# A change to a kernel

A Trainium2 kernel in raw Bass. Each change is traced through the code before it is run; then its result is given, and at the end why.

## The inputs

From the reference program:

~~~python
kernel_name = 'mk_lm_tower_d2_tok_ids512_r4_9b88ed'
~~~

The reference program's inputs, by name, type and shape:

~~~text
x: int32 [4, 512]
L0_tok_token_emb: float32 [128, 128]
L0_tok_time_lin_w: float32 [64]
L0_tok_time_lin_b: float32 [64]
L0_tok_time_w: float32 [64]
L0_tok_time_b: float32 [64]
L0_tok_vel_w1: float32 [64]
L0_tok_vel_b1: float32 [64]
L0_tok_vel_w2: float32 [128, 64]
L0_tok_vel_b2: float32 [128]
L0_tok_vel_ln_g: float32 [128]
L0_tok_vel_ln_b: float32 [128]
L0_tok_dur_lin_w: float32 [64]
L0_tok_dur_lin_b: float32 [64]
L0_tok_dur_w: float32 [64]
L0_tok_dur_b: float32 [64]
L0_attn_Wq: float32 [1024, 128]
L0_attn_Wk: float32 [1024, 128]
L0_attn_Wv: float32 [1024, 128]
L0_attn_Wu: float32 [128, 1024]
L0_ffn_gfc1_w: float32 [128, 128]
L0_ffn_gfc1_b: float32 [128]
L0_ffn_gfc2_w: float32 [8, 128]
L0_ffn_gfc2_b: float32 [8]
L0_ffn_W1: float32 [512, 128]
L0_ffn_b1: float32 [512]
L0_ffn_W2: float32 [128, 512]
L0_ffn_b2: float32 [128]
L0_ffn_ln_g: float32 [128]
L0_ffn_ln_b: float32 [128]
L0_ffn_tv_W1: float32 [8, 512, 128]
L0_ffn_tv_b1: float32 [8, 512]
L0_ffn_tv_W2: float32 [8, 128, 512]
L0_ffn_tv_b2: float32 [8, 128]
L0_ffn_tv_ln_g: float32 [8, 128]
L0_ffn_tv_ln_b: float32 [8, 128]
L1_attn_w_q: float32 [128, 512]
L1_attn_w_k: float32 [128, 512]
L1_attn_w_v: float32 [128, 512]
L1_attn_w_out: float32 [512, 128]
L1_attn_b_out: float32 [128]
L1_ffn_w1: float32 [64, 128, 256]
L1_ffn_b1: float32 [64, 256]
L1_ffn_w2: float32 [64, 256, 128]
L1_ffn_b2: float32 [64, 128]
L1_ffn_router_w: float32 [128, 64]
L1_ffn_router_b: float32 [64]
~~~

## The kernel

This version passes the check below. Parts that the changes do not touch are left out, as marked.

~~~python
import math
import concourse.bass as bass
from concourse import mybir
from contextlib import ExitStack
F32 = mybir.dt.float32
F32R = mybir.dt.float32r
BF16 = mybir.dt.bfloat16
I32 = mybir.dt.int32
ALU = mybir.AluOpType
ACT = mybir.ActivationFunctionType
AX = mybir.AxisListType
B, S, D = 4, 512, 128
T = B * S
NC = T // 512
H = 8
DH1 = 64
F0 = 512
E0 = 8
E, HF, TOPK = 64, 256, 42
DROP = E - TOPK
PADS = -DROP % 8
VC = 6
LN_EPS = 1e-5
LAG = 3
P0 = 4 * F0 // 2 + 5
C_ID, C_ONES, C_MASK = 0, 128, 256
C_IDX, C_POS, C_POW, C_INC, C_VN, C_TN = 384, 390, 392, 424, 456, 496
C_ALL = 498
R_LW, R_LB, R_W, R_B, R_B2, R_G, R_BETA, R_ALL = 0, 128, 256, 384, 512, 640, 768, 896
K_VW1, K_VB1, K_GB1, K_LNG, K_LNB, K_TVG, K_TVB, K_BOUT, K_ALL = 0, 1, 2, 3, 4, 5, 13, 21, 22
def vocabulary_tower(nc, tok, consts, rows, cols, emb, vel_w2t, a0, gfc1t, gfc2t, gfc2b, ffn, a1, rw, rb, ew, eb2,
                     comb_dram, out):
    ctx = ExitStack()
    with ctx:
        def sb(name, shape, dt):
            return ctx.enter_context(nc.sbuf_tensor(name, shape, dt))
        def sem(name):
            return ctx.enter_context(nc.semaphore(name))
        HT = sb("residual", [128, T], F32)
        XN = sb("normed", [128, T], F32)
        XHI = sb("normed_hi", [128, T], F32R)
        XLO = sb("normed_lo", [128, T], F32R)
        CS = sb("constants", [128, C_ALL], F32)
        RW_ = sb("row_params", [128, R_ALL], F32)
        CP = sb("col_params", [128, K_ALL], F32)
        V2T = sb("vel_w2t", [64, 128], F32)
        IDB = sb("ident_bf16", [128, 128], BF16)
        MKB = sb("mask_bf16", [128, 128], BF16)
        FA = sb("arena_f32", [128, 21568], F32)
        RA = sb("arena_f32r", [128, 17408], F32R)
        SM = sb("small", [128, 256], F32)
        def fa(at, n):
            return FA[:, at:at + n]
        def ra(at, n):
            return RA[:, at:at + n]
        ident = CS[:, C_ID:C_ID + 128]
        mean_w = CS[:, C_ONES:C_ONES + 128]
        mask = CS[:, C_MASK:C_MASK + 128]
        SQ = [fa(512 * i, 512) for i in range(2)]
        STD = [fa(1024 + 512 * i, 512) for i in range(2)]
        TOKI = fa(2048, 2048).bitcast(I32)
        TOKF = fa(4096, 2048)
        TAB = fa(19501, 768)
        PH = fa(20269, 384)
        KQ = fa(20653, 384)
        VE = fa(21037, 128)
        VH = fa(21165, 40)
        VSQ = fa(21205, 128)
        THI, TLO = ra(0, 768), ra(768, 768)
        OH = [ra(11264 + 2048 * i, 2048) for i in range(2)]
        PB = [fa(2048 + 2048 * i, 2048).rearrange("p (i t) -> p i t", i=4) for i in range(2)]
        WL = fa(6144, 4096).rearrange("p (w c) -> p w c", w=4)
        XTM = ra(0, 4096)
        MN = ra(4096, 4096)
        XTB = ra(8192, 1024)
        QHI = [ra(11264 + 1024 * i, 512) for i in range(2)]
        QLO = [ra(11776 + 1024 * i, 512) for i in range(2)]
        PTHI = [ra(13312 + 1024 * i, 512) for i in range(2)]
        PTLO = [ra(13824 + 1024 * i, 512) for i in range(2)]
        OHI = [ra(15360 + 1024 * i, 512) for i in range(2)]
        OLO = [ra(15872 + 1024 * i, 512) for i in range(2)]
        NMAX = SM[:, 0:8]
        DEN = SM[:, 8:16]
        RDEN = SM[:, 16:24]
        TV = fa(10240, 9 * P0).rearrange("p (e c) -> p e c", e=9)
        WM = [fa(2048 + P0 * i, P0) for i in range(2)]
        H1F = [fa(4106 + 512 * i, 512) for i in range(2)]
        RES = [fa(19501 + 512 * i, 512) for i in range(2)]
# ... lines 89 to 91 left out
        GMB = fa(20669, 128)
        G1HI, G1LO = ra(0, 128), ra(128, 128)
        WSP = [ra(11264 + 2048 * i, 2048) for i in range(2)]
        H1HI = [ra(15360 + 1024 * i, 512) for i in range(2)]
        H1LO = [ra(15872 + 1024 * i, 512) for i in range(2)]
        GS = SM[:, 24:28]
        G = SM[:, 32:64].rearrange("p (b e) -> p b e", b=B)
        LNG, LNB = SM[:, 64:65], SM[:, 65:66]
        WRAW = [fa(6144 + 514 * i, 514) for i in range(2)]
        HG = [fa(2048 + 1024 * i, 1024) for i in range(4)]
        CB = [fa(10240 + 2048 * i, 2048) for i in range(2)]
        CT = FA[0:E, 14336:14336 + T]
        LG = fa(16384, 1024).rearrange("p (c e) -> p c e", c=16)
        PR = fa(17408, 1024).rearrange("p (c e) -> p c e", c=16)
        CW = fa(18432, 1024).rearrange("p (c e) -> p c e", c=16)
        KP = fa(19456, 1024).rearrange("p (c e) -> p c e", c=16)
        LW = fa(20480, 16 * (E + PADS)).rearrange("p (c e) -> p c e", c=16)
        RWT = fa(9220, E)
        RBT = fa(9284, E)
        EB2 = FA[0:E, 9348:9348 + 128]
        HHI = [ra(1024 * i, 1024) for i in range(2)]
        HLO = [ra(2048 + 1024 * i, 1024) for i in range(2)]
        WHI = [ra(4096 + 1024 * i, 512) for i in range(2)]
        WLO = [ra(4608 + 1024 * i, 512) for i in range(2)]
        V8 = SM[:, 72:80]
        RS16 = SM[:, 80:96]
        MX16 = SM[:, 96:112]
        RP16 = SM[:, 112:128]
        D16 = SM[:, 128:144]
        EPS = SM[:, 144:145]
        ONE = CS[:, C_POW:C_POW + 1]
        TN = CS[:, C_TN:C_TN + 2]
        O1, O2, SEM_, SEMC = SM[:, 148:149], SM[:, 149:150], SM[:, 150:151], SM[:, 151:152]
        VM, VV, VS, VR = SM[:, 152:153], SM[:, 153:154], SM[:, 154:155], SM[:, 155:156]
        TVS, T8 = SM[:, 156:158], SM[:, 160:168]
        PS = ctx.enter_context(nc.psum_tensor("banks", [128, 8 * 512], F32))
        def bank(i, n=1):
            return PS[:, 512 * i:512 * (i + n)]
        ld = {k: sem("ld_" + k) for k in ("tok", "const", "rows", "a0", "a1", "ffn", "moe")}
        dve_seq = sem("dve_seq")
        names = """tok_split onehot onehot_used tab_phase tab_sin vel_gelu vel_e vel_sq vel_std emb_tab emb_mm emb_out
            bf_ready eps_ready
            ln_mean ln_xc ln_sq ln_var ln_std ln_out ln_src x_hi x_lo
            xt_mm xt_hi xt_lo mn_mm mn_hi mn_lo
            rden p_pool zero_banks xtb_hi xtb_lo q_mm q_hi q_lo s_mm nmax exp p_done pt_mm pt_hi pt_lo av o_hi o_lo y_mm y_add
            gate_w gate_mm gate_sum gate_bc gate_g gate_done mod w_hi w_lo h1_mm h1_act h1_hi h1_lo y0_mm res0 lnp
            ffn_out logit_mm router dist probs pair comb comb_t comb_s comb_out seed
            wsplit h_mm gelu scaled hh hl down final out_done""".split()
        s = {k: sem(k) for k in names}
        wld = [sem(f"ld_expert{i}") for i in range(2)]
        cbd = [sem(f"ld_comb{i}") for i in range(2)]
        block = ctx.enter_context(nc.Block())
        def three(pe, o, w_hi, w_lo, x_hi, x_lo, start, stop, **kw):
            pe.matmul(o, w_hi, x_hi, start=start, stop=False, **kw)
            pe.matmul(o, w_hi, x_lo, start=False, stop=False, **kw)
            return pe.matmul(o, w_lo, x_hi, start=False, stop=stop, **kw)
        def bchunk(t, c):
            return t[:, 512 * c:512 * (c + 1)]
        ORDER = [[3, 2, 1, 0], [0, 1, 2, 3]]
        SBANK = [0, 1, 2, 5]
        def seen(layer, c):
            return 128 * (c + 1) if layer == 0 else 512
        def first_query(layer, j):
            return 128 * j if layer == 0 else 0
        @block.sync
        def _(sp):
            sp.dma_start(TOKI, tok.partition_broadcast(128)).then_inc(ld["tok"], 16)
            sp.dma_start(CS[:, :], consts).then_inc(ld["const"], 16)
            sp.dma_start(CP[:, :], cols).then_inc(ld["rows"], 16)
            sp.dma_start(RW_[:, :], rows.partition_broadcast(128)).then_inc(ld["rows"], 16)
            sp.dma_start(TAB[:, 0:128], emb).then_inc(ld["rows"], 16)
            sp.dma_start(V2T[:, :], vel_w2t).then_inc(ld["rows"], 16)
            sp.dma_start(WL, a0).then_inc(ld["a0"], 16)
            sp.dma_start(TV, ffn.rearrange("e p c -> p e c")).then_inc(ld["ffn"], 16)
            sp.wait_ge(s["emb_out"], 4)
            sp.dma_start(GF1, gfc1t).then_inc(ld["ffn"], 16)
            sp.dma_start(GF2, gfc2t).then_inc(ld["ffn"], 16)
            sp.dma_start(GF2B, gfc2b.partition_broadcast(128)).then_inc(ld["ffn"], 16)
            sp.wait_ge(s["mn_lo"], H)
            sp.wait_ge(s["mn_hi"], H)
            sp.dma_start(WL[0:DH1], a1).then_inc(ld["a1"], 16)
            sp.wait_ge(s["mn_lo"], 2 * H)
            sp.wait_ge(s["mn_hi"], 2 * H)
            sp.dma_start(RWT, rw).then_inc(ld["moe"], 16)
            sp.dma_start(RBT, rb.partition_broadcast(128)).then_inc(ld["moe"], 16)
            sp.dma_start(EB2, eb2).then_inc(ld["moe"], 16)
            sp.wait_ge(s["comb_s"], 4)
            sp.dma_start(comb_dram, CT).then_inc(s["comb_out"], 16)
            sp.wait_ge(s["comb_out"], 16)
            def expert(e, i):
                if not isinstance(e, int):
                    sp.wait_ge(s["gelu"], 4 * (e - 1))
                sp.dma_start(WRAW[i], ew[bass.ds(e, 1), :, :].rearrange("o p c -> (o p) c")).then_inc(wld[i], 16)
                if not isinstance(e, int):
                    sp.wait_ge(s["scaled"], 4 * (e - 1))
                sp.dma_start(CB[i], comb_dram[bass.ds(e, 1), :].rearrange("o t -> (o t)").partition_broadcast(128))\
                    .then_inc(cbd[i], 16)
            expert(0, 0)
            expert(1, 1)
            with sp.Fori(1, E // 2) as pair:
                expert(2 * pair, 0)
                expert(2 * pair + 1, 1)
            sp.wait_ge(s["final"], NC)
            sp.dma_start(out, HT[:, :]).then_inc(s["out_done"], 16)
            sp.wait_ge(s["out_done"], 16)
        @block.gpsimd
        def _(pool):
            def split_x(norm, n):
                for c in range(NC):
                    pool.wait_ge(s["ln_out"], NC * norm + c + 1)
                    nc.gpsimd.tensor_copy(bchunk(XHI, c), bchunk(XN, c)).then_inc(s["x_hi"], 1)
                    pool.wait_ge(s["x_hi"], NC * n + c + 1)
                    nc.gpsimd.tensor_tensor(bchunk(XLO, c), bchunk(XN, c), bchunk(XHI, c).bitcast(F32), ALU.subtract)\
                        .then_inc(s["x_lo"], 1)
            def attention(layer):
                w = [seen(layer, c) for c in ORDER[layer]]
                with pool.Fori(0, B) as b:
                    for h in range(H):
                        for c in range(3):
                            i = h % 2
                            pool.wait_ge(s["rden"], 4 * (H * B * layer + H * b + h) + c + 1)
                            nc.gpsimd.tensor_tensor(PB[i][:, c, 0:w[c]], PB[i][:, c, 0:w[c]],
                                                    RDEN[:, 4 * i + c:4 * i + c + 1].to_broadcast([128, w[c]]),
                                                    ALU.mult).then_inc(s["p_pool"], 1)
            split_x(0, 0)
            attention(0)
            split_x(1, 1)
            for m in range(4 * B):
                pool.wait_ge(s["h1_act"], m + 1)
                if m >= 2:
                    pool.wait_ge(s["y0_mm"], m - 1)
                nc.gpsimd.tensor_copy(H1HI[m % 2], H1F[m % 2]).then_inc(s["h1_hi"], 1)
                pool.wait_ge(s["h1_hi"], m + 1)
                nc.gpsimd.tensor_tensor(H1LO[m % 2], H1F[m % 2], H1HI[m % 2].bitcast(F32), ALU.subtract)\
                    .then_inc(s["h1_lo"], 1)
            split_x(3, 2)
            attention(1)
            split_x(4, 3)
            def split_weights(e, i):
                pool.wait_ge(wld[i], 8 * (e - i) + 16)
                nc.gpsimd.tensor_tensor(WHI[i], WRAW[i][:, 0:512], ONE.to_broadcast([128, 512]), ALU.mult)\
                    .then_inc(s["pair"], 1)
                pool.wait_ge(s["pair"], e + 1)
                nc.gpsimd.tensor_tensor(WLO[i], WRAW[i][:, 0:512], WHI[i].bitcast(F32), ALU.subtract)\
                    .then_inc(s["wsplit"], 1)
            for e in range(2):
                split_weights(e, e)
            with pool.Fori(1, E // 2) as pair:
                for i in range(2):
                    pool.wait_ge(s["down"], 4 * (2 * pair + i) - 4)
                    split_weights(2 * pair + i, i)
        @block.scalar
        def _(act):
            A = nc.scalar.activation
# ... lines 246 to 250 left out
            tab = TAB.rearrange("p (k d) -> p k d", k=VC)
            A(tab[:, 1:5, 64:128], PH[:, 0:256].rearrange("p (k d) -> p k d", k=4), ACT.Sin).then_inc(s["tab_sin"], 1)
            A(tab[:, 5, :], PH[:, 256:384], ACT.Sin).then_inc(s["tab_sin"], 1)
            act.wait_ge(s["vel_sq"], 1)
            act.wait_ge(s["eps_ready"], 1)
            A(VS[0:40], VV[0:40], ACT.Sqrt, bias=EPS[0:40]).then_inc(s["vel_std"], 1)
            for c in range(NC):
                act.wait_ge(s["emb_mm"], c + 1)
                A(bchunk(HT, c), bank(c), ACT.Copy).then_inc(s["emb_out"], 1)
            def norm(n):
                def square(c):
                    g = NC * n + c
                    act.wait_ge(s["ln_xc"], g + 1)
                    if g >= 2:
                        act.wait_ge(s["ln_var"], g - 1)
                    A(SQ[c % 2], bchunk(XN, c), ACT.Square).then_inc(s["ln_sq"], 1)
                def root(c):
                    g = NC * n + c
                    act.wait_ge(s["ln_var"], g + 1)
                    if g >= 2:
                        act.wait_ge(s["ln_out"], g - 1)
                    A(STD[c % 2], bank(2 + c % 2), ACT.Sqrt, bias=EPS).then_inc(s["ln_std"], 1)
                square(0)
                for c in range(NC):
                    if c + 1 < NC:
                        square(c + 1)
                    root(c)
            def tokens_out(layer):
                for c in range(NC):
                    act.wait_ge(s["xt_mm"], NC * layer + c + 1)
                    A(XTM[:, 1024 * c:1024 * c + 512], bank(4 + c), ACT.Copy).then_inc(s["xt_hi"], 1)
            def head_matrices(layer):
                scale = 1 / math.sqrt(D) if layer == 0 else 1 / math.sqrt(DH1)
                for h in range(H):
                    act.wait_ge(s["mn_mm"], H * layer + h + 1)
                    A(MN[:, 512 * h:512 * h + 128], bank(h % 4)[:, 0:128], ACT.Copy, scale=scale)
                    A(MN[:, 512 * h + 256:512 * h + 384], bank(h % 4)[:, 128:256], ACT.Copy).then_inc(s["mn_hi"], 1)
            def attention(layer):
                w = [seen(layer, c) for c in ORDER[layer]]
                lo = [first_query(layer, j) for j in ORDER[layer]]
                def query(n, i):
                    act.wait_ge(s["q_mm"], n)
                    A(QHI[i], bank(0), ACT.Copy).then_inc(s["q_hi"], 1)
                query((H * B + 1) * layer + 1, 0)
                def step(b, h, first, second):
                    i, v = h % 2, H * b + h
                    one, two = H * B * layer + v, (H * B + 1) * layer + v
                    def part(j):
                        act.wait_ge(s["pt_mm"], 4 * two + j + 1)
                        if j >= 2:
                            act.wait_ge(s["av"], 4 * two + j - 1)
                        A(PTHI[j % 2][:, lo[j]:512], bank(3 + j % 2)[:, lo[j]:512], ACT.Copy).then_inc(s["pt_hi"], 1)
                    def exps(c):
                        act.wait_ge(s["nmax"], 4 * one + c + 1)
                        A(PB[i][:, c, 0:w[c]], bank(SBANK[c])[:, 0:w[c]], ACT.Exp, bias=NMAX[:, 4 * i + c:4 * i + c + 1],
                          accum_out=DEN[:, 4 * i + c:4 * i + c + 1]).then_inc(s["exp"], 1)
                    if second:
                        part(0)
                        part(1)
                    if first:
                        exps(0)
                        exps(1)
                    if second:
                        part(2)
                    if first:
                        exps(2)
                    if second:
                        part(3)
                    if first:
                        query(two + 2, 1 - i)
                        exps(3)
                    if second:
                        act.wait_ge(s["av"], 4 * two + 4)
                        A(OHI[1 - i], bank(6), ACT.Copy).then_inc(s["o_hi"], 1)
                    if first and h == 0:
                        A(XTB[:, 0:512], XTM.bitcast(F32)[:, bass.ds(1024 * b, 512)], ACT.Copy).then_inc(s["xtb_hi"], 1)
                with act.Fori(0, B) as b:
                    for h in range(H):
                        step(b, h, True, True)
                step(B, 0, False, True)
                step(B, 1, False, False)
            norm(0)
            head_matrices(0)
            tokens_out(0)
            attention(0)
            norm(1)
            act.wait_ge(ld["ffn"], 64)
            A(G1HI, GF1, ACT.Copy).then_inc(s["gate_w"], 1)
            for b in range(B):
                act.wait_ge(s["gate_mm"], b + 1)
                A(fa(512 * b, 512), bank(4 + b), ACT.Relu, bias=CP[:, K_GB1:K_GB1 + 1], accum_out=GS[:, b:b + 1])\
                    .then_inc(s["gate_sum"], 1)
            for b in range(B):
                act.wait_ge(s["mod"], b + 1)
                if b >= 2:
                    act.wait_ge(s["y0_mm"], 4 * (b - 1))
                A(WSP[b % 2][:, 0:1024], WM[b % 2][:, 0:1024], ACT.Copy).then_inc(s["w_hi"], 1)
                for j in range(4):
                    m = 4 * b + j
                    act.wait_ge(s["h1_mm"], m + 1)
                    if m >= 2:
                        act.wait_ge(s["h1_lo"], m - 1)
                    A(H1F[j % 2], bank(j % 2), ACT.Relu, bias=WM[b % 2][:, 1024 + j:1025 + j]).then_inc(s["h1_act"], 1)
            norm(2)
            norm(3)
            head_matrices(1)
            tokens_out(1)
            attention(1)
            norm(4)
            act.wait_ge(s["router"], 1)
            A(PR, LG, ACT.Exp).then_inc(s["dist"], 1)
            act.wait_ge(s["router"], 2)
            A(CW, PR, ACT.Exp).then_inc(s["dist"], 1)
            for c in range(NC):
                act.wait_ge(s["comb_t"], c + 1)
                A(CT[:, 512 * c:512 * (c + 1)], bank(c)[0:E], ACT.Copy).then_inc(s["comb_s"], 1)
            def hi_part(m, k):
                act.wait_ge(s["scaled"], m + 1)
                if not isinstance(m, int) or m >= 2:
                    act.wait_ge(s["down"], m - 1)
                A(HHI[k % 2], HG[k % 4], ACT.Copy).then_inc(s["hh"], 1)
            for k in range(4):
                act.wait_ge(s["h_mm"], k + 1)
# ... lines 374 to 377 left out
            def expert(e, i):
                for k in range(4):
                    m = 4 * e + k
                    act.wait_ge(s["h_mm"], m + 1)
                    act.wait_ge(s["hl"], m - 3)
                    g = A(HG[k % 4], bank(4 + 2 * (k % 2), 2), ACT.Gelu, bias=WRAW[i][:, 512 + k // 2:513 + k // 2])
                    g.then_inc(s["gelu"], 1)
                    hi_part(m - 1, k + 3)
# ... lines 386 to 391 left out
        def _(dve):
            V = nc.vector
            seq = [0]
            def link(ins):
                seq[0] += 1
                ins.then_inc(dve_seq, 1)
                dve.wait_ge(dve_seq, seq[0])
            V.memset(EPS, LN_EPS).then_inc(s["eps_ready"], 1)
            dve.wait_ge(ld["const"], 16)
            dve.wait_ge(ld["tok"], 16)
# ... lines 402 to 442 left out
            link(V.reduce_sum(VR[0:40], VSQ[0:40], AX.X))
            V.tensor_scalar(VV[0:40], VR[0:40], 1.0 / D, None, ALU.mult).then_inc(s["vel_sq"], 1)
            dve.wait_ge(s["vel_std"], 1)
            link(V.reciprocal(VS[0:40], VS[0:40]))
# ... lines 447 to 450 left out
            link(V.tensor_copy(THI, TAB))
            V.tensor_tensor(TLO, TAB, THI.bitcast(F32), ALU.subtract).then_inc(s["emb_tab"], 1)
            for k in range(VC):
                if k >= 2:
                    dve.wait_ge(s["onehot_used"], k - 1)
                V.tensor_scalar(OH[k % 2], TOKF, CS[:, C_IDX + k:C_IDX + k + 1], None, ALU.is_equal)\
                    .then_inc(s["onehot"], 1)
            def norm(n, src):
                def center(c):
                    g = NC * n + c
                    dve.wait_ge(s["ln_mean"], g + 1)
                    V.tensor_tensor(bchunk(XN, c), bchunk(src, c), bank(c % 2), ALU.subtract).then_inc(s["ln_xc"], 1)
                def scale(c):
                    g = NC * n + c
                    dve.wait_ge(s["ln_std"], g + 1)
                    link(V.reciprocal(STD[c % 2], STD[c % 2]))
                    V.tensor_tensor(bchunk(XN, c), bchunk(XN, c), STD[c % 2], ALU.mult).then_inc(s["ln_out"], 1)
                center(0)
                for c in range(NC):
                    if c + 1 < NC:
                        center(c + 1)
                    scale(c)
            def tokens_out(layer):
                for c in range(NC):
                    dve.wait_ge(s["xt_hi"], NC * layer + c + 1)
                    V.tensor_tensor(XTM[:, 1024 * c + 512:1024 * (c + 1)], bank(4 + c),
                                    XTM[:, 1024 * c:1024 * c + 512].bitcast(F32), ALU.subtract).then_inc(s["xt_lo"], 1)
            def head_matrices(layer):
                scale = 1 / math.sqrt(D) if layer == 0 else 1 / math.sqrt(DH1)
                for h in range(H):
                    dve.wait_ge(s["mn_hi"], H * layer + h + 1)
                    V.scalar_tensor_tensor(MN[:, 512 * h + 128:512 * h + 256], bank(h % 4)[:, 0:128], scale,
                                           MN[:, 512 * h:512 * h + 128].bitcast(F32), ALU.mult, ALU.subtract)
                    V.tensor_tensor(MN[:, 512 * h + 384:512 * h + 512], bank(h % 4)[:, 128:256],
                                    MN[:, 512 * h + 256:512 * h + 384].bitcast(F32), ALU.subtract)\
                        .then_inc(s["mn_lo"], 1)
            def attention(layer):
# ... lines 488 to 493 left out
                def query(n, i):
                    dve.wait_ge(s["q_hi"], n)
                    V.tensor_tensor(QLO[i], bank(0), QHI[i].bitcast(F32), ALU.subtract).then_inc(s["q_lo"], 1)
                query((H * B + 1) * layer + 1, 0)
                dve.wait_ge(s["zero_banks"], layer + 1)
                def step(b, h, first, second):
                    i, v = h % 2, H * b + h
                    one, two = H * B * layer + v, (H * B + 1) * layer + v
                    def part(j):
                        dve.wait_ge(s["pt_hi"], 4 * two + j + 1)
                        V.tensor_tensor(PTLO[j % 2][:, lo[j]:512], bank(3 + j % 2)[:, lo[j]:512],
                                        PTHI[j % 2][:, lo[j]:512].bitcast(F32), ALU.subtract).then_inc(s["pt_lo"], 1)
                    def top(c):
                        dve.wait_ge(s["s_mm"], 4 * one + c + 1)
                        V.tensor_reduce(NMAX[:, 4 * i + c:4 * i + c + 1], bank(SBANK[c])[:, 0:w[c]], AX.X, ALU.max,
                                        negate=True).then_inc(s["nmax"], 1)
                    def over(c):
                        col = slice(4 * i + c, 4 * i + c + 1)
                        dve.wait_ge(s["exp"], 4 * one + c + 1)
                        V.reciprocal(RDEN[:, col], DEN[:, col]).then_inc(s["rden"], 1)
                    if first:
                        top(0)
                    dve.wait_ge(s["o_hi"], (H * B + 2) * layer + v + 1)
                    V.tensor_tensor(OLO[i], bank(6), OHI[i].bitcast(F32), ALU.subtract).then_inc(s["o_lo"], 1)
                    if first:
                        top(1)
                    if second:
                        part(0)
                        part(1)
                    if h == 1:
                        at = bass.ds(512 * ((b + B - 1) % B), 512) if not isinstance(b, int) else slice(1536, 2048)
                        dve.wait_ge(s["y_mm"], (B + 1) * layer + b + 1)
                        V.tensor_tensor(HT[:, at], bank(7), HT[:, at], ALU.add).then_inc(s["y_add"], 1)
                    if first:
                        over(0)
                        top(2)
                        over(1)
                    if second:
                        part(2)
                    if first:
                        over(2)
                    if second:
                        part(3)
                    if first:
                        query(two + 2, 1 - i)
                        top(3)
                        over(3)
                        dve.wait_ge(s["rden"], 4 * one + 4)
                        V.tensor_scalar(PB[i][:, 3, 0:w[3]], PB[i][:, 3, 0:w[3]], RDEN[:, 4 * i + 3:4 * i + 4], None,
                                        ALU.mult).then_inc(s["p_done"], 1)
                    if first and h == 0:
                        dve.wait_ge(s["av"], 4 * two + 4)
                        V.tensor_copy(XTB[:, 512:1024], XTM.bitcast(F32)[:, bass.ds(1024 * b + 512, 512)])\
                            .then_inc(s["xtb_lo"], 1)
# ... lines 548 to 556 left out
            norm(1, HT)
            dve.wait_ge(s["gate_w"], 1)
            V.tensor_tensor(G1LO, GF1, G1HI.bitcast(F32), ALU.subtract).then_inc(s["gate_w"], 1)
            for b in range(B):
                dve.wait_ge(s["gate_sum"], b + 1)
                if b:
                    dve.wait_ge(s["gate_g"], b)
                V.tensor_scalar(GMB, GS[:, b:b + 1].to_broadcast([128, 128]), 1.0 / S, None, ALU.mult)\
                    .then_inc(s["gate_bc"], 1)
                dve.wait_ge(s["gate_g"], b + 1)
                link(V.tensor_tensor(G[:, b, :], bank(0)[:, 8 * b:8 * b + 8], GF2B, ALU.add))
            for col, base, o in ((K_TVG, K_LNG, LNG), (K_TVB, K_LNB, LNB)):
# ... lines 569 to 571 left out
            def modulate(b):
                if b >= 2:
                    dve.wait_ge(s["res0"], b - 1)
                    dve.wait_ge(s["h1_act"], 4 * (b - 1))
                for e in range(E0):
                    ins = V.scalar_tensor_tensor(WM[b % 2], TV[:, 1 + e, :], G[:, b, e:e + 1],
                                                 TV[:, 0, :] if e == 0 else WM[b % 2], ALU.mult, ALU.add)
                    if e < E0 - 1:
                        link(ins)
                ins.then_inc(s["mod"], 1)
            def finish(b):
                dve.wait_ge(s["y0_mm"], 4 * (b + 1))
                V.scalar_tensor_tensor(bchunk(XN, b), bank(2 + b % 2), WM[b % 2][:, 1028:1029], bchunk(XN, b),
                                       ALU.add, ALU.add).then_inc(s["res0"], 1)
            for b in range(B):
                modulate(b)
                dve.wait_ge(s["w_hi"], b + 1)
                V.tensor_tensor(WSP[b % 2][:, 1024:2048], WM[b % 2][:, 0:1024], WSP[b % 2][:, 0:1024].bitcast(F32),
                                ALU.subtract).then_inc(s["w_lo"], 1)
                if b >= 1:
                    finish(b - 1)
            finish(B - 1)
            norm(2, XN)
            for c in range(NC):
                dve.wait_ge(s["ln_out"], NC * 2 + c + 1)
                link(V.tensor_scalar(bchunk(XN, c), bchunk(XN, c), LNG, LNB, ALU.mult, ALU.add))
                ins = V.tensor_tensor(bchunk(HT, c), bchunk(HT, c), bchunk(XN, c), ALU.add)
                ins.then_inc(s["ffn_out"], 1)
            norm(3, HT)
            head_matrices(1)
# ... lines 602 to 604 left out
            for c in range(NC):
                V.tensor_scalar(bchunk(HT, c), bchunk(HT, c), CP[:, K_BOUT:K_BOUT + 1], None, ALU.add)\
                    .then_inc(s["ln_src"], 1)
            norm(4, HT)
            dve.wait_ge(s["logit_mm"], 1)
            dve.wait_ge(ld["moe"], 48)
            def over(x):
                return x.unsqueeze(2).to_broadcast([128, 16, E])
# ... lines 613 to 616 left out
            link(V.tensor_tensor(LG, LG, over(MX16), ALU.subtract))
            V.tensor_scalar(LG, LG, -87.33654, None, ALU.max).then_inc(s["router"], 1)
            dve.wait_ge(s["router"], 1)
            link(V.tensor_scalar(LW[:, :, 0:E], LG, -1.0, None, ALU.mult))
# ... lines 621 to 628 left out
            link(V.tensor_reduce(MX16, PR, AX.X, ALU.max))
            V.tensor_tensor(PR, PR, over(MX16), ALU.subtract).then_inc(s["router"], 1)
            link(V.tensor_scalar(KP, LW[:, :, 0:E], 0.0, None, ALU.is_ge))
            dve.wait_ge(s["dist"], 2)
            link(V.tensor_tensor(CW, CW, KP, ALU.mult))
            link(V.reduce_sum(D16, CW, AX.X))
            link(V.reciprocal(D16, D16))
            V.tensor_tensor(CW, CW, over(D16), ALU.mult).then_inc(s["comb"], 1)
            def lo_part(m, k):
                dve.wait_ge(s["hh"], m + 1)
                V.tensor_tensor(HLO[k % 2], HG[k % 4], HHI[k % 2].bitcast(F32), ALU.subtract).then_inc(s["hl"], 1)
            def weigh(m, k, i):
                dve.wait_ge(s["gelu"], m + 1)
                V.tensor_tensor(HG[k % 4], HG[k % 4], CB[i][:, 1024 * (k % 2):1024 * (k % 2) + 1024], ALU.mult)\
                    .then_inc(s["scaled"], 1)
            def expert(e, i, first=False):
                for k in range(4):
                    m = 4 * e + k
                    if k == 0:
                        dve.wait_ge(cbd[i], 8 * (e - i) + 16)
                    weigh(m, k, i)
                    if not (first and k == 0):
                        lo_part(m - 1, k + 3)
# ... lines 652 to 658 left out
            for c in range(NC):
                V.tensor_tensor(bchunk(HT, c), bchunk(HT, c), bank(c), ALU.add).then_inc(s["final"], 1)
        @block.tensor
        def _(pe):
            pe.wait_ge(ld["rows"], 64)
            pe.wait_ge(s["vel_gelu"], 1)
            pe.matmul(bank(7)[0:40, 0:128], VH[0:64], V2T[:, :], start=True, stop=True).then_inc(s["vel_e"], 1)
            pe.wait_ge(s["emb_tab"], 1)
            for k in range(VC):
                pe.wait_ge(s["onehot"], k + 1)
                for c in range(NC):
                    o = bank(c)
                    pe.matmul(o, THI[:, 128 * k:128 * (k + 1)], bchunk(OH[k % 2], c), start=(k == 0), stop=False)
                    ins = pe.matmul(o, TLO[:, 128 * k:128 * (k + 1)], bchunk(OH[k % 2], c), start=False,
                                    stop=(k == VC - 1))
                    if k == VC - 1:
                        ins.then_inc(s["emb_mm"], 1)
                if k < VC - 1:
                    ins.then_inc(s["onehot_used"], 1)
            def norm(n, src, ready):
                def mean(c):
                    g = NC * n + c
                    ready(c)
                    if c >= 2:
                        pe.wait_ge(s["ln_xc"], g - 1)
                    pe.matmul(bank(c % 2), mean_w, bchunk(src, c), start=True, stop=True).then_inc(s["ln_mean"], 1)
                def var(c):
                    g = NC * n + c
                    pe.wait_ge(s["ln_sq"], g + 1)
                    if g >= 2:
                        pe.wait_ge(s["ln_std"], g - 1)
                    pe.matmul(bank(2 + c % 2), mean_w, SQ[c % 2], start=True, stop=True).then_inc(s["ln_var"], 1)
                mean(0)
                for c in range(NC):
                    if c + 1 < NC:
                        mean(c + 1)
                    var(c)
            def tokens_out(layer):
                n = 0 if layer == 0 else 3
                for c in range(NC):
                    pe.wait_ge(s["ln_out"], NC * n + c + 1)
                    for j in range(4):
                        ins = pe.transpose(bank(4 + c)[:, 128 * j:128 * (j + 1)],
                                           XN[:, 512 * c + 128 * j:512 * c + 128 * (j + 1)], ident)
                    ins.then_inc(s["xt_mm"], 1)
            def head_matrices(layer):
                k = 128 if layer == 0 else DH1
                pe.wait_ge(ld["a0" if layer == 0 else "a1"], 16)
                pe.wait_ge(s["ln_std"], NC * (1 if layer == 0 else 4))
                for h in range(H):
                    if h >= 4:
                        pe.wait_ge(s["mn_lo"], H * layer + h - 3)
                    hs = slice(128 * h, 128 * (h + 1))
                    pe.matmul(bank(h % 4)[:, 0:128], WL[0:k, 0, hs], WL[0:k, 1, hs], start=True, stop=True)
                    pe.matmul(bank(h % 4)[:, 128:256], WL[0:k, 2, hs], WL[0:k, 3, hs], start=True, stop=True)\
                        .then_inc(s["mn_mm"], 1)
            def attention(layer):
                pe.wait_ge(s["x_lo"], NC * (1 if layer == 0 else 3))
                pe.wait_ge(s["mn_lo"], H * (layer + 1))
                pe.wait_ge(s["xt_lo"], NC * (layer + 1))
                def query(b, h):
                    m = MN[:, 512 * h:512 * h + 256]
                    at = bass.ds(512 * b, 512)
                    three(pe, bank(0), m[:, 0:128], m[:, 128:256], XHI[:, at], XLO[:, at], True, True)\
                        .then_inc(s["q_mm"], 1)
                query(0, 0)
                pe.wait_ge(s["p_done"], (H * B + 1) * layer + 1)
                pe.matmul(bank(7), XTB[:, 0:128], XTB[:, 0:512], start=True, stop=False, skip_group_check=True)
                pe.matmul(bank(6), XTB[:, 0:128], XTB[:, 0:512], start=True, stop=True).then_inc(s["zero_banks"], 1)
                def step(b, h, first, second):
                    i, v = h % 2, H * b + h
                    one, two = H * B * layer + v, (H * B + 1) * layer + v
                    def turn(k):
# ... lines 732 to 740 left out
                        for c in range(j if layer == 0 else 0, 4):
                            ins = pe.transpose(bank(3 + k % 2)[:, 128 * c:128 * (c + 1)],
                                               PB[1 - i][:, ORDER[layer].index(c), 128 * j:128 * (j + 1)], ident)
                        ins.then_inc(s["pt_mm"], 1)
                    def scores(k):
                        c = ORDER[layer][k]
# ... lines 747 to 761 left out
                        pe.matmul(o, QHI[i][:, qs], xl, start=False, stop=False)
                        pe.matmul(o, QLO[i][:, qs], xh, start=False, stop=True).then_inc(s["s_mm"], 1)
                    def mix(k):
                        j = ORDER[layer][k]
# ... lines 766 to 776 left out
                    def project():
                        g = (h - 2) % H
                        pe.wait_ge(s["o_lo"], (H * B + 2) * layer + v + 1)
                        if g == 0:
                            pe.wait_ge(s["y_add"], (B + 1) * layer + b + 1)
                        n = MN[:, 512 * g + 256:512 * g + 512]
                        ins = three(pe, bank(7), n[:, 0:128], n[:, 128:256], OHI[i], OLO[i], g == 0, g == H - 1,
                                    skip_group_check=True)
                        if g == H - 1:
                            ins.then_inc(s["y_mm"], 1)
                    if first:
                        scores(0)
# ... lines 789 to 811 left out
                step(B, 1, False, False)
            norm(0, HT, lambda c: pe.wait_ge(s["emb_out"], NC))
            head_matrices(0)
            tokens_out(0)
            attention(0)
            norm(1, HT, lambda c: pe.wait_ge(s["y_add"], B + 1))
            pe.wait_ge(s["x_lo"], 2 * NC)
            pe.wait_ge(s["gate_w"], 2)
            for b in range(B):
                three(pe, bank(4 + b), G1HI, G1LO, bchunk(XHI, b), bchunk(XLO, b), True, True).then_inc(s["gate_mm"], 1)
            for b in range(B):
                pe.wait_ge(s["gate_bc"], b + 1)
                pe.matmul(bank(0)[:, 8 * b:8 * b + 8], GMB, GF2, start=True, stop=True).then_inc(s["gate_g"], 1)
            def up(m):
                b, j = m // 4, m % 4
                if j == 0:
                    pe.wait_ge(s["w_lo"], b + 1)
                if m >= 2:
                    pe.wait_ge(s["h1_act"], m - 1)
                w = WSP[b % 2]
                three(pe, bank(m % 2), w[:, 128 * j:128 * (j + 1)], w[:, 1024 + 128 * j:1024 + 128 * (j + 1)],
                      bchunk(XHI, b), bchunk(XLO, b), True, True).then_inc(s["h1_mm"], 1)
            def down0(m):
                b, j = m // 4, m % 4
                if j == 0 and b >= 2:
                    pe.wait_ge(s["res0"], b - 1)
                pe.wait_ge(s["h1_lo"], m + 1)
                w = WSP[b % 2]
                three(pe, bank(2 + b % 2), w[:, 512 + 128 * j:512 + 128 * (j + 1)],
                      w[:, 1536 + 128 * j:1536 + 128 * (j + 1)], H1HI[m % 2], H1LO[m % 2], j == 0, j == 3)\
                    .then_inc(s["y0_mm"], 1)
            for m in range(4 * B + 2):
                if m < 4 * B:
                    up(m)
                if m >= 2:
                    down0(m - 2)
            norm(2, XN, lambda c: pe.wait_ge(s["res0"], B))
            norm(3, HT, lambda c: pe.wait_ge(s["ffn_out"], c + 1))
            head_matrices(1)
            tokens_out(1)
            attention(1)
            norm(4, HT, lambda c: pe.wait_ge(s["ln_src"], c + 1))
            pe.wait_ge(ld["moe"], 48)
            pe.wait_ge(s["ln_out"], 5 * NC)
            for c in range(16):
                ins = pe.matmul(PS[:, 2048 + E * c:2048 + E * (c + 1)], XN[:, 128 * c:128 * (c + 1)], RWT, start=True,
                                stop=True)
            ins.then_inc(s["logit_mm"], 1)
            pe.wait_ge(s["comb"], 1)
            for c in range(NC):
                for j in range(4):
                    ins = pe.transpose(bank(c)[0:E, 128 * j:128 * (j + 1)], CW[:, 4 * c + j, :], ident)
                ins.then_inc(s["comb_t"], 1)
            pe.wait_ge(s["comb_s"], NC)
            for c in range(NC):
                pe.matmul(bank(c), EB2, CT[:, 512 * c:512 * (c + 1)], start=True, stop=False, skip_group_check=True)
            pe.wait_ge(s["x_lo"], 4 * NC)
            def rise(m, k, i):
                if not isinstance(m, int) or m >= 2:
                    pe.wait_ge(s["gelu"], m - 1)
                f = slice(128 * (k // 2), 128 * (k // 2 + 1))
                for j in range(2):
                    c = 2 * (k % 2) + j
                    ins = three(pe, bank(4 + 2 * (k % 2) + j), WHI[i][:, f], WLO[i][:, f], bchunk(XHI, c), bchunk(XLO, c),
                                True, True)
                ins.then_inc(s["h_mm"], 1)
            def fall(m, k, i, last=False):
                pe.wait_ge(s["hl"], m + 1)
                f = slice(256 + 128 * (k // 2), 256 + 128 * (k // 2 + 1))
                for j in range(2):
                    c = 2 * (k % 2) + j
                    h = slice(512 * j, 512 * (j + 1))
                    ins = three(pe, bank(c), WHI[i][:, f], WLO[i][:, f], HHI[k % 2][:, h], HLO[k % 2][:, h], False, last,
                                skip_group_check=True)
                ins.then_inc(s["down"], 1)
            def expert(e, i):
                pe.wait_ge(s["wsplit"], e + 1)
                for k in range(4):
                    rise(4 * e + k, k, i)
                    if not (isinstance(e, int) and e == 0 and k < LAG):
                        fall(4 * e + k - LAG, (k - LAG) % 4, i if k >= LAG else 1 - i)
# ... lines 893 to 899 left out
def kernel(**inputs):
# ... lines 901 to 931 left out
    def by_head(w, n):
        return w.reshape(H, n, -1).transpose(1, 0, 2).reshape(n, -1)
# ... lines 934 to 937 left out
    def modulated(w1, w2, b1, b2):
        return np.concatenate([w1.T, w2.T.reshape(4, 128, D).transpose(1, 0, 2).reshape(128, -1),
                               b1.reshape(4, 128).T, b2[:, None]], 1)
# ... lines 941 to 954 left out
    args = [nc.dram_tensor("in_" + k, v.shape, mybir.dt.from_np(v.dtype), kind="ExternalInput").ap()
            for k, v in given.items()]
    comb = nc.dram_tensor("comb", (E, T), F32, kind="Internal").ap()
    out = nc.dram_tensor("out", (D, T), F32, kind="ExternalOutput").ap()
# ... lines 959 to 962 left out
~~~

## The check

Each version is built for the chip and then run in the instruction-level simulator with its race detector on. The run must end, and the outputs must be finite and agree with the reference within bounds. A version can fail by a data race, a semaphore race, a deadlock, NaN or inf, wrong values, a read of memory that it has not written, or a refusal by the build. The simulator fills memory that was never written with NaN and refuses most reads of bytes that still belong to an earlier tile.

## Change 1, to the kernel above

~~~diff
--- before.py
+++ after.py
@@ -56,8 +56,7 @@
         ident = CS[:, C_ID:C_ID + 128]
         mean_w = CS[:, C_ONES:C_ONES + 128]
         mask = CS[:, C_MASK:C_MASK + 128]
-        SQ = [fa(512 * i, 512) for i in range(2)]
-        STD = [fa(1024 + 512 * i, 512) for i in range(2)]
+        SQ = [fa(512 * i, 512) for i in range(NC)]
         TOKI = fa(2048, 2048).bitcast(I32)
         TOKF = fa(4096, 2048)
         TAB = fa(19501, 768)
@@ -123,6 +122,7 @@
         TN = CS[:, C_TN:C_TN + 2]
         O1, O2, SEM_, SEMC = SM[:, 148:149], SM[:, 149:150], SM[:, 150:151], SM[:, 151:152]
         VM, VV, VS, VR = SM[:, 152:153], SM[:, 153:154], SM[:, 154:155], SM[:, 155:156]
+        RSTD = SM[:, 168:184]
         TVS, T8 = SM[:, 156:158], SM[:, 160:168]
         PS = ctx.enter_context(nc.psum_tensor("banks", [128, 8 * 512], F32))
         def bank(i, n=1):
@@ -131,10 +131,10 @@
         dve_seq = sem("dve_seq")
         names = """tok_split onehot onehot_used tab_phase tab_sin vel_gelu vel_e vel_sq vel_std emb_tab emb_mm emb_out
             bf_ready eps_ready
-            ln_mean ln_xc ln_sq ln_var ln_std ln_out ln_src x_hi x_lo
+            ln_mean ln_xc ln_sq ln_var ln_std ln_rstd ln_bc ln_out ln_src x_hi x_lo
             xt_mm xt_hi xt_lo mn_mm mn_hi mn_lo
             rden p_pool zero_banks xtb_hi xtb_lo q_mm q_hi q_lo s_mm nmax exp p_done pt_mm pt_hi pt_lo av o_hi o_lo y_mm y_add
-            gate_w gate_mm gate_sum gate_bc gate_g gate_done mod w_hi w_lo h1_mm h1_act h1_hi h1_lo y0_mm res0 lnp
+            gate_w gate_mm gate_sum gate_bc gate_g gate_done mod w_hi w_lo h1_mm h1_act h1_lo y0_mm res0 lnp
             ffn_out logit_mm router dist probs pair comb comb_t comb_s comb_out seed
             wsplit h_mm gelu scaled hh hl down final out_done""".split()
         s = {k: sem(k) for k in names}
@@ -196,10 +196,8 @@
             sp.wait_ge(s["out_done"], 16)
         @block.gpsimd
         def _(pool):
-            def split_x(norm, n):
+            def split_x(n):
                 for c in range(NC):
-                    pool.wait_ge(s["ln_out"], NC * norm + c + 1)
-                    nc.gpsimd.tensor_copy(bchunk(XHI, c), bchunk(XN, c)).then_inc(s["x_hi"], 1)
                     pool.wait_ge(s["x_hi"], NC * n + c + 1)
                     nc.gpsimd.tensor_tensor(bchunk(XLO, c), bchunk(XN, c), bchunk(XHI, c).bitcast(F32), ALU.subtract)\
                         .then_inc(s["x_lo"], 1)
@@ -213,20 +211,16 @@
                             nc.gpsimd.tensor_tensor(PB[i][:, c, 0:w[c]], PB[i][:, c, 0:w[c]],
                                                     RDEN[:, 4 * i + c:4 * i + c + 1].to_broadcast([128, w[c]]),
                                                     ALU.mult).then_inc(s["p_pool"], 1)
-            split_x(0, 0)
+            split_x(0)
             attention(0)
-            split_x(1, 1)
+            split_x(1)
             for m in range(4 * B):
                 pool.wait_ge(s["h1_act"], m + 1)
-                if m >= 2:
-                    pool.wait_ge(s["y0_mm"], m - 1)
-                nc.gpsimd.tensor_copy(H1HI[m % 2], H1F[m % 2]).then_inc(s["h1_hi"], 1)
-                pool.wait_ge(s["h1_hi"], m + 1)
                 nc.gpsimd.tensor_tensor(H1LO[m % 2], H1F[m % 2], H1HI[m % 2].bitcast(F32), ALU.subtract)\
                     .then_inc(s["h1_lo"], 1)
-            split_x(3, 2)
+            split_x(2)
             attention(1)
-            split_x(4, 3)
+            split_x(3)
             def split_weights(e, i):
                 pool.wait_ge(wld[i], 8 * (e - i) + 16)
                 nc.gpsimd.tensor_tensor(WHI[i], WRAW[i][:, 0:512], ONE.to_broadcast([128, 512]), ALU.mult)\
@@ -257,24 +251,23 @@
             for c in range(NC):
                 act.wait_ge(s["emb_mm"], c + 1)
                 A(bchunk(HT, c), bank(c), ACT.Copy).then_inc(s["emb_out"], 1)
-            def norm(n):
+            def norm(n, split=None):
                 def square(c):
-                    g = NC * n + c
-                    act.wait_ge(s["ln_xc"], g + 1)
-                    if g >= 2:
-                        act.wait_ge(s["ln_var"], g - 1)
-                    A(SQ[c % 2], bchunk(XN, c), ACT.Square).then_inc(s["ln_sq"], 1)
+                    act.wait_ge(s["ln_xc"], NC * n + c + 1)
+                    A(SQ[c], bchunk(XN, c), ACT.Square).then_inc(s["ln_sq"], 1)
                 def root(c):
-                    g = NC * n + c
-                    act.wait_ge(s["ln_var"], g + 1)
-                    if g >= 2:
-                        act.wait_ge(s["ln_out"], g - 1)
-                    A(STD[c % 2], bank(2 + c % 2), ACT.Sqrt, bias=EPS).then_inc(s["ln_std"], 1)
-                square(0)
+                    act.wait_ge(s["ln_var"], NC * n + c + 1)
+                    A(RSTD[:, 4 * c:4 * c + 4], bank(7)[:, 4 * c:4 * c + 4], ACT.Sqrt, bias=EPS)\
+                        .then_inc(s["ln_std"], 1)
                 for c in range(NC):
-                    if c + 1 < NC:
-                        square(c + 1)
-                    root(c)
+                    square(c)
+                    if c >= 1:
+                        root(c - 1)
+                root(NC - 1)
+                if split is not None:
+                    for c in range(NC):
+                        act.wait_ge(s["ln_out"], NC * n + c + 1)
+                        A(bchunk(XHI, c), bchunk(XN, c), ACT.Copy).then_inc(s["x_hi"], 1)
             def tokens_out(layer):
                 for c in range(NC):
                     act.wait_ge(s["xt_mm"], NC * layer + c + 1)
@@ -329,11 +322,11 @@
                         step(b, h, True, True)
                 step(B, 0, False, True)
                 step(B, 1, False, False)
-            norm(0)
+            norm(0, 0)
             head_matrices(0)
             tokens_out(0)
             attention(0)
-            norm(1)
+            norm(1, 1)
             act.wait_ge(ld["ffn"], 64)
             A(G1HI, GF1, ACT.Copy).then_inc(s["gate_w"], 1)
             for b in range(B):
@@ -350,13 +343,16 @@
                     act.wait_ge(s["h1_mm"], m + 1)
                     if m >= 2:
                         act.wait_ge(s["h1_lo"], m - 1)
-                    A(H1F[j % 2], bank(j % 2), ACT.Relu, bias=WM[b % 2][:, 1024 + j:1025 + j]).then_inc(s["h1_act"], 1)
+                        act.wait_ge(s["y0_mm"], m - 1)
+                    b1 = WM[b % 2][:, 1024 + j:1025 + j]
+                    A(H1F[j % 2], bank(j % 2), ACT.Relu, bias=b1)
+                    A(H1HI[j % 2], bank(j % 2), ACT.Relu, bias=b1).then_inc(s["h1_act"], 1)
             norm(2)
-            norm(3)
+            norm(3, 2)
             head_matrices(1)
             tokens_out(1)
             attention(1)
-            norm(4)
+            norm(4, 3)
             act.wait_ge(s["router"], 1)
             A(PR, LG, ACT.Exp).then_inc(s["dist"], 1)
             act.wait_ge(s["router"], 2)
@@ -457,18 +453,20 @@
                     .then_inc(s["onehot"], 1)
             def norm(n, src):
                 def center(c):
-                    g = NC * n + c
-                    dve.wait_ge(s["ln_mean"], g + 1)
-                    V.tensor_tensor(bchunk(XN, c), bchunk(src, c), bank(c % 2), ALU.subtract).then_inc(s["ln_xc"], 1)
+                    dve.wait_ge(s["ln_mean"], NC * n + c + 1)
+                    V.tensor_tensor(bchunk(XN, c), bchunk(src, c), bank(c), ALU.subtract).then_inc(s["ln_xc"], 1)
+                def invert(c):
+                    dve.wait_ge(s["ln_std"], NC * n + c + 1)
+                    V.reciprocal(RSTD[:, 4 * c:4 * c + 4], RSTD[:, 4 * c:4 * c + 4]).then_inc(s["ln_rstd"], 1)
                 def scale(c):
-                    g = NC * n + c
-                    dve.wait_ge(s["ln_std"], g + 1)
-                    link(V.reciprocal(STD[c % 2], STD[c % 2]))
-                    V.tensor_tensor(bchunk(XN, c), bchunk(XN, c), STD[c % 2], ALU.mult).then_inc(s["ln_out"], 1)
-                center(0)
+                    dve.wait_ge(s["ln_bc"], NC * n + c + 1)
+                    V.tensor_tensor(bchunk(XN, c), bchunk(XN, c), bank(c), ALU.mult).then_inc(s["ln_out"], 1)
+                for c in range(NC):
+                    center(c)
+                invert(0)
                 for c in range(NC):
                     if c + 1 < NC:
-                        center(c + 1)
+                        invert(c + 1)
                     scale(c)
             def tokens_out(layer):
                 for c in range(NC):
@@ -676,23 +674,27 @@
                 if k < VC - 1:
                     ins.then_inc(s["onehot_used"], 1)
             def norm(n, src, ready):
-                def mean(c):
-                    g = NC * n + c
+                def var(c):
+                    pe.wait_ge(s["ln_sq"], NC * n + c + 1)
+                    for j in range(4):
+                        ins = pe.matmul(bank(7)[:, 4 * c + j:4 * c + j + 1], SQ[c][:, 128 * j:128 * (j + 1)], mean_w[:, 0:1],
+                                        start=True, stop=True)
+                    ins.then_inc(s["ln_var"], 1)
+                def spread(c):
+                    pe.wait_ge(s["ln_rstd"], NC * n + c + 1)
+                    for j in range(4):
+                        ins = pe.matmul(bank(c)[:, 128 * j:128 * (j + 1)],
+                                        RSTD[:, 4 * c + j:4 * c + j + 1].to_broadcast([128, 128]), ident, start=True,
+                                        stop=True)
+                    ins.then_inc(s["ln_bc"], 1)
+                for c in range(NC):
                     ready(c)
-                    if c >= 2:
-                        pe.wait_ge(s["ln_xc"], g - 1)
-                    pe.matmul(bank(c % 2), mean_w, bchunk(src, c), start=True, stop=True).then_inc(s["ln_mean"], 1)
-                def var(c):
-                    g = NC * n + c
-                    pe.wait_ge(s["ln_sq"], g + 1)
-                    if g >= 2:
-                        pe.wait_ge(s["ln_std"], g - 1)
-                    pe.matmul(bank(2 + c % 2), mean_w, SQ[c % 2], start=True, stop=True).then_inc(s["ln_var"], 1)
-                mean(0)
+                    pe.matmul(bank(c), mean_w, bchunk(src, c), start=True, stop=True).then_inc(s["ln_mean"], 1)
                 for c in range(NC):
-                    if c + 1 < NC:
-                        mean(c + 1)
                     var(c)
+                    if c >= 1:
+                        spread(c - 1)
+                spread(NC - 1)
             def tokens_out(layer):
                 n = 0 if layer == 0 else 3
                 for c in range(NC):
@@ -704,7 +706,7 @@
             def head_matrices(layer):
                 k = 128 if layer == 0 else DH1
                 pe.wait_ge(ld["a0" if layer == 0 else "a1"], 16)
-                pe.wait_ge(s["ln_std"], NC * (1 if layer == 0 else 4))
+                pe.wait_ge(s["ln_out"], NC * (1 if layer == 0 else 4))
                 for h in range(H):
                     if h >= 4:
                         pe.wait_ge(s["mn_lo"], H * layer + h - 3)
~~~

### Trace

1. Hunks in order.
 - `SQ` becomes four 512-column slices, FA 0..2047; `STD` (FA 1024..2047) goes.
 - `RSTD = SM[:, 168:184]` is new.
 - Semaphores `ln_rstd` and `ln_bc` are added; `h1_hi` goes.
 - Pool: the XHI and H1HI copies go, with their waits on `ln_out`, `y0_mm` and `h1_hi`.
 - ACT `norm`: `square`/`root` rewritten; `root` reads `bank(7)[:, 4c:4c+4]` into RSTD; an optional XHI copy increments `x_hi`.
 - ACT FFN: a second Relu writes H1HI, with a new wait on `y0_mm`.
 - DVE `norm`: center from `bank(c)`, `invert` on RSTD, scale from `bank(c)`.
 - PE `norm`: four means into banks 0..3, `var` into bank 7 columns, `spread` into banks 0..3.
 - `head_matrices` waits on `ln_out` instead of `ln_std`.

2. Space and names. FA 0..2047 was SQ plus STD before, and PB and TOKI start at 2048. SM: `T8` ends at 168, so 168..183 meets no printed name. The gate Relu writes `fa(512 * b, 512)`, over SQ. ACT has already waited for all four `ln_var` of norm(1) in `root`, so PE has finished reading SQ. No printed line still uses `STD` or `h1_hi`.

3. Arithmetic of the new norm. `var`: stationary SQ[c][:, 128j:128j+128], moving `mean_w[:, 0:1]`, giving [128 tokens, 1] of column means. `root` takes the square root with EPS and `invert` the reciprocal. `spread`: the stationary is RSTD's column broadcast to 128 columns, the moving operand is `ident`, so out[m, n] = sum over p of RSTD[p]·ident[p, n] = RSTD[n]. Every feature row gets its token's factor. Each output is 128 columns in one bank, SBUF fp32 in, PSUM out. In DVE `scale` only one input is PSUM. Values and memories agree.

4. Semaphore progress, n=0. PE issues four means once `emb_out` is 4. DVE centers 0..3 need `ln_mean` 1..4. ACT runs square(0), square(1), root(0), square(2), root(1), square(3), root(2), root(3). PE runs var(0), var(1), spread(0), var(2), spread(1), var(3), spread(2), spread(3). DVE runs invert(0), invert(1), scale(0), and so on. spread(0) needs `ln_rstd` 1, from invert(0), from root(0), from var(0). scale(0) stands behind invert(1), which needs root(1), which needs square(2) and var(1), both ahead of spread(0) or independent of it. The last trip needs root(3), from var(3), from square(3). There is no cycle.

5. Banks 0..3. Does spread(c) overwrite means still being read? spread(c) waits for `ln_rstd` c+1, whose chain runs root(c), var(c), square(c), `ln_xc` c+1, center(c). Ordered. Means of norm(3) write bank c after `ffn_out` c+1, which follows scale(c) of norm(2). Norm(2) waits for `res0` = 4, which covers banks 2 and 3; banks 0 and 1 were last read by ACT before `h1_act` 16, which precedes `h1_lo` 16, waited by down0(15). Norm(1) waits for `y_add` B+1; the attention details are partly left out, but that addition follows the final projections.

6. Bank 7 within a norm. Can PE be writing it while ACT reads it?
 - PE: `ins = pe.matmul(bank(7)[:, 4 * c + j:4 * c + j + 1], ...)`, gated only by `pe.wait_ge(s["ln_sq"], NC * n + c + 1)`.
 - ACT: `A(RSTD[:, 4 * c:4 * c + 4], bank(7)[:, 4 * c:4 * c + 4], ACT.Sqrt, bias=EPS)`, gated only by `ln_var` ≥ c+1.
 - First trip: var(0) is done and `ln_var` is 1. ACT finishes square(1), making `ln_sq` 2. That frees var(1) on PE. ACT's next instruction is root(0), whose wait is already met or soon met.
 - root(0) reads columns 0..3 while var(1) writes columns 4..7 of the same bank, on all 128 partitions.
 - Is there an edge root(0) → var(1)? PE would have to wait first for `ln_std` or `ln_rstd` 1, or for another increment that follows root(0) on ACT. spread(0) does wait for `ln_rstd` 1, but it stands after var(1). No edge.
 - Is there an edge var(1) → root(0)? root(0) asks for `ln_var` 1, not 2. No edge.
 The bytes are disjoint, so the values do not race. The Trainium skill's PSUM page, however, states that a TensorE write and a ScalarE read in one bank and 32-partition quadrant collide even at disjoint columns, and that the hardware does not arbitrate. The removed code alternated banks 2 and 3 and waited for `ln_std` g-1 before reusing one; both protections went with this hunk.

7. Middle and last trips of bank 7. var(2) follows spread(0) on PE, which waited for root(0) and invert(0), but root(1) is ordered with var(2) by nothing: root(1) waits for `ln_var` 2, and var(2) for `ln_sq` 3, which square(2) raises immediately before root(1). root(2) and var(3) stand likewise. root(3) is alone. Three unordered pairs occur in each norm, five norms over, and the release of both sides by the same ACT instruction makes them nearly simultaneous.

8. Bank 7 between phases. Norm(2)'s var(0) follows square(0), behind the gate Relu's bank 7 read on ACT. Norm(1) and norm(4) follow the last `y_add` by `ready`. tokens_out writes bank 7 after head_matrices waited for `ln_out`, which follows every root. These close.

9. FFN. ACT at m waits for `y0_mm` m-1, i.e. down0(m-2), issued on PE right after up(m). up(m) needs `h1_act` m-1 and, at j=0, `w_lo` b+1. At m=2: up(2), then down0(0) with `h1_lo` 1, then ACT goes on. At m=4, up(4) needs `w_lo` 2 and hence ACT past m=3, which needs down0(1), issued in PE trip 3. At m=15, down0(13) follows up(15). No deadlock. Both Relus read the bank before the single `h1_act`; the ScalarE queue is strict FIFO, and the next up on that bank waits for it. H1HI's earlier reader, down0(m-2), is covered.

10. XHI on ACT. It is written after `ln_out`; its previous PE readers finished before the next norm's chain. Pool reads it after `x_hi` NC·n+c+1, with n = 0..3 matching the four split calls. The wait `ln_out` NC·1 or NC·4 in head_matrices fits norms 0 and 3.

11. Weighing. Arithmetic, progress and SBUF ordering close. What remains is step 6: unordered PE writes and ACT reads in bank 7 at disjoint columns, first with var(1) against root(0) in norm(0). It stands on every schedule as a missing order, and the check counts a PSUM bank conflict as a race. The residual doubt is whether the detector compares whole banks or only bytes. The forecast is a bank-conflict race.

Verdict before the run: it fails with a data race (chance of passing: 30 in 100).

### Result

The version failed with a data race.

~~~text
PsumBankConflict: PSUM bank conflict (core 0): Activation READ(banks) and the earlier PE WRITE(banks) both use PSUM bank 7, partitions 0-31, and nothing orders them: the earlier instruction is PE instruction #61 and engine Activation is only synchronized with PE instructions through #57.
Prior Instruction I-3177 :  PE Matmult out=[dt.float32@banks_set+3591:[[4096, 128], [1, 1]]] in=[dt.float32@constants_set+128:[[498, 128], [1, 1]], dt.float32@arena_f32_set+896:[[21568, 128], [1, 128]]] start_tensor_calc=True stop_tensor_calc=True tile_size=(128, 128) tile_position=(0, 0)  update:S[ln_var]++1
Current Instruction I-528 : ACT Activation wait:S[ln_var]>=1 out=[dt.float32@small_set+168:[[256, 128], [1, 4]]] in=[dt.float32@banks_set+3584:[[4096, 128], [1, 4]], dt.float32@small_set+144:[[256, 128], [1, 1]], 1, 0] func=ActivationFunctionType.Sqrt  update:S[ln_std]++1
~~~

## Trying a fix

Step 6 found it: I-528 is `root(0)`, reading from 3584, bank 7's start; I-3177, PE #61, is `var(1)` at `j=3`, writing 3591, column 7. `ln_var` orders PE only through #57. Each chunk needs its own bank; banks 4..7 are free during `norm`.

~~~diff
--- before.py
+++ after.py
@@ -258,5 +258,5 @@
                 def root(c):
                     act.wait_ge(s["ln_var"], NC * n + c + 1)
-                    A(RSTD[:, 4 * c:4 * c + 4], bank(7)[:, 4 * c:4 * c + 4], ACT.Sqrt, bias=EPS)\
+                    A(RSTD[:, 4 * c:4 * c + 4], bank(4 + c)[:, 4 * c:4 * c + 4], ACT.Sqrt, bias=EPS)\
                         .then_inc(s["ln_std"], 1)
                 for c in range(NC):
@@ -678,5 +678,5 @@
                     pe.wait_ge(s["ln_sq"], NC * n + c + 1)
                     for j in range(4):
-                        ins = pe.matmul(bank(7)[:, 4 * c + j:4 * c + j + 1], SQ[c][:, 128 * j:128 * (j + 1)], mean_w[:, 0:1],
+                        ins = pe.matmul(bank(4 + c)[:, 4 * c + j:4 * c + j + 1], SQ[c][:, 128 * j:128 * (j + 1)], mean_w[:, 0:1],
                                         start=True, stop=True)
                     ins.then_inc(s["ln_var"], 1)
~~~

With `bank(4 + c)`, a pending `root(c)` never shares a bank with a later `var`. Earlier readers of banks 4..7 precede `ln_sq`, directly on ACT or through `ln_xc` on DVE; later writers wait for `ln_out`, `x_lo` or the next `ln_sq`. No wait is added, so no new deadlock arises. The left-out attention lines and a second fault hidden behind the first remain the risk. Chance of passing: 88 in 100.

The patched version passed the check.

The run confirms that spreading the statistics over banks 4 to 7 cures the fault, with no wait added and the change's overlap kept; it was not run on a chip. It gives up only the single shared bank. "Each chunk needs its own bank" is too strong: the kernel before the change reused two banks behind waits. The forecast names its risk in the left-out attention lines; none showed in the run.

## Why change 1 failed

The rule that decides is per bank and 32-partition quadrant, not per byte: the Trainium skill's PSUM page states that a TensorE write and a ScalarE read there collide even at disjoint columns. Before the change, banks 2 and 3 alternated and PE waited for `ln_std` ≥ g-1 before reusing one. On a chip, accesses that overlap in time would raise the collision error and the read could return wrong data.

The trace in hindsight. Step 6 decided it. Step 7's count holds: each norm has three unordered pairs, root(0)/var(1), root(1)/var(2) and root(2)/var(3). The doubt in step 11, whether the detector compares "whole banks or only bytes", is settled: it reports disjoint columns of one bank. Step 5's closing of norm(1), and step 8's of the handover after attention, rest partly on attention lines left out.

To carry over. When a change packs per-chunk PSUM results into columns of one bank, check that any two accesses by different engines among TensorE, ScalarE and VectorE to one bank and quadrant are ordered, reads and writes alike, disjoint columns included.
